# Reworked schedule of the two-layer conditional residual kernel: half-width first batch, split start-up loads, deferred last output group and a borrowed PSUM bank

A Trainium2 kernel in raw Bass, reviewed for correctness before it was run.

## The reference

~~~python
import numpy as np
import jax
import jax.numpy as jnp
def _softmax(x, axis=-1):
    return jax.nn.softmax(x, axis=axis)
def _gelu(x):
    return jax.nn.gelu(x, approximate=True)
def _silu(x):
    return jax.nn.silu(x)
def _sigmoid(x):
    return jax.nn.sigmoid(x)
def _layernorm(x, axis=-1, eps=1e-05):
    m = jnp.mean(x, axis=axis, keepdims=True)
    v = jnp.var(x, axis=axis, keepdims=True)
    return (x - m) / jnp.sqrt(v + eps)
def _scatter_add(tgt, idx, src, axis=0):
    return tgt.at[idx].add(src)
def _segment_sum(src, seg, n):
    return jax.ops.segment_sum(src, seg, n)
kernel_name = 'mk_cond_resid_d2_seqx_r4_1578d0'
def setup_inputs(seed: int=0):
    np.random.seed(seed)
    _w = jnp.asarray
    def _rec_inputs():
        import jax
        import jax.numpy as jnp
        _rk = jax.random.key(seed)
        x = 7.22e-05 + 1 * jax.random.normal(jax.random.fold_in(_rk, 1), (8, 256, 1024), jnp.float32)
        _lenS = 256 - jax.random.randint(jax.random.fold_in(_rk, 7), (8,), 0, max(1, 256 // 4) + 1, jnp.int32)
        _lenS2 = 256 - jax.random.randint(jax.random.fold_in(_rk, 8), (8,), 0, max(1, 256 // 4) + 1, jnp.int32)
        condB_coeff = 0.00219231 + 0.0100837 * jax.random.normal(jax.random.fold_in(_rk, 11), (8,), jnp.float32)
        itok_B_0_23 = jax.random.randint(jax.random.fold_in(_rk, 13), (8,), 0, 24, jnp.int32)
        _validS = jnp.arange(256)[None, :] < _lenS[:, None]
        _validS2 = jnp.arange(256)[None, :] < _lenS2[:, None]
        _causal = jnp.tril(jnp.ones((256, 256), dtype=bool))
        mask_Bx4096x4096_ik1 = jnp.where(jnp.ones((8, 1024, 1024), dtype=bool), 1, 0).astype(jnp.int32)
        return (x, condB_coeff, itok_B_0_23, mask_Bx4096x4096_ik1)
    x, condB_coeff, itok_B_0_23, mask_Bx4096x4096_ik1 = _rec_inputs()
    def _L0_cond_setup():
        import jax, jax.numpy as jnp
        import numpy as np
        B, S, D_IN, D_OUT = (4, 128, 1024, 1024)
        key = jax.random.key(seed)
        k1, k2, k3, k4, k5 = jax.random.split(key, 5)
        hidden_states = jax.random.normal(k1, (B, S, D_IN), dtype=jnp.float32)
        W = jax.random.normal(k2, (D_OUT, D_IN), dtype=jnp.float32) * 0.02
        b = jax.random.normal(k3, (D_OUT,), dtype=jnp.float32) * 0.02
        coeff = jax.random.normal(k4, (B,), dtype=jnp.float32) * 0.01
        mask = jax.random.randint(k5, (B, D_IN, D_OUT), 0, 2, dtype=jnp.int32)
        return {'hidden_states': hidden_states, 'W': W, 'b': b, 'coeff': coeff, 'mask': mask}
    _L0_cond_all = _L0_cond_setup()
    _L0_cond_in = {k: v for k, v in _L0_cond_all.items() if k in ('W', 'b')}
    del _L0_cond_all
    def _L1_cond_setup():
        import jax, jax.numpy as jnp
        import numpy as np
        R = 16
        ALPHA = 32
        SCALING = ALPHA / R
        SLOTS = 32
        IN_F = 1024
        OUT_F = 1024
        B, T = (8, 256)
        key = jax.random.key(seed)
        k1, k2, k3, k4, k5, k6 = jax.random.split(key, 6)
        x = jax.random.normal(k1, (B, T, IN_F), dtype=jnp.float32)
        adapter_mapping = jax.random.randint(k2, (B,), 0, SLOTS, dtype=jnp.int32)
        W = jax.random.normal(k3, (OUT_F, IN_F), dtype=jnp.float32) * 0.02
        b = jax.random.normal(k4, (OUT_F,), dtype=jnp.float32) * 0.02
        lora_As = jax.random.normal(k5, (SLOTS, IN_F, R), dtype=jnp.float32) * 0.02
        lora_Bs = jax.random.normal(k6, (SLOTS, R, OUT_F), dtype=jnp.float32) * 0.02
        return {'x': x, 'adapter_mapping': adapter_mapping, 'W': W, 'b': b, 'lora_As': lora_As, 'lora_Bs': lora_Bs}
    _L1_cond_all = _L1_cond_setup()
    _L1_cond_in = {k: v for k, v in _L1_cond_all.items() if k in ('W', 'b', 'lora_As', 'lora_Bs')}
    del _L1_cond_all
    return {'x': x, 'condB_coeff': condB_coeff, 'itok_B_0_23': itok_B_0_23, 'mask_Bx4096x4096_ik1': mask_Bx4096x4096_ik1, 'L0_cond_W': _L0_cond_in['W'], 'L0_cond_b': _L0_cond_in['b'], 'L1_cond_W': _L1_cond_in['W'], 'L1_cond_b': _L1_cond_in['b'], 'L1_cond_lora_As': _L1_cond_in['lora_As'], 'L1_cond_lora_Bs': _L1_cond_in['lora_Bs']}
def reference(x, condB_coeff, itok_B_0_23, mask_Bx4096x4096_ik1, L0_cond_W, L0_cond_b, L1_cond_W, L1_cond_b, L1_cond_lora_As, L1_cond_lora_Bs):
    import jax
    import jax.numpy as jnp
    def _L0_cond_ref(hidden_states, W, b, coeff, mask):
        import jax, jax.numpy as jnp
        import numpy as np
        B, S, D_IN, D_OUT = (4, 128, 1024, 1024)
        output = jnp.einsum('bsi,oi->bso', hidden_states, W) + b
        sign = (2 * mask - 1).astype(hidden_states.dtype)
        diff = jnp.einsum('bsi,bio->bso', hidden_states, sign)
        return output + diff * coeff[:, None, None]
    def _L1_cond_ref(x, adapter_mapping, W, b, lora_As, lora_Bs):
        import jax, jax.numpy as jnp
        import numpy as np
        R = 16
        ALPHA = 32
        SCALING = ALPHA / R
        SLOTS = 32
        IN_F = 1024
        OUT_F = 1024
        B, T = (8, 256)
        base_out = jnp.einsum('bti,oi->bto', x, W) + b
        A = lora_As[adapter_mapping]
        Bm = lora_Bs[adapter_mapping]
        lora_h = jnp.einsum('bti,bir->btr', x, A)
        lora_out = jnp.einsum('btr,bro->bto', lora_h, Bm)
        return base_out + lora_out * SCALING
    x = x + _L0_cond_ref(x, L0_cond_W, L0_cond_b, condB_coeff, mask_Bx4096x4096_ik1)
    x = x + _L1_cond_ref(x, itok_B_0_23, L1_cond_W, L1_cond_b, L1_cond_lora_As, L1_cond_lora_Bs)
    return x
_drawn_inputs = setup_inputs
def setup_inputs(seed=0):
    import zlib
    import numpy as np
    out = dict(_drawn_inputs(seed))
    spreads = {}
    factors = {'L0_cond_b': 3.411, 'L1_cond_b': 4.716}
    for name, (base, spread) in spreads.items():
        noise = np.random.default_rng([zlib.crc32(name.encode()), seed]).standard_normal(out[name].shape)
        drawn = base * np.exp(spread * noise) if base else spread * noise
        out[name] = jnp.asarray(drawn.astype(out[name].dtype))
    for name, factor in factors.items():
        out[name] = (out[name] * factor).astype(out[name].dtype)
    return out
~~~

## The kernel before

This version passed the check below.

~~~python
from contextlib import ExitStack
import concourse.bass as bass
from concourse import mybir
ALU = mybir.AluOpType
ACT = mybir.ActivationFunctionType
F32 = mybir.dt.float32
F32R = mybir.dt.float32r
I32 = mybir.dt.int32
P = 128
BANK = 512
RING = 4
SCALING = 2.0
def cond_residual_two_layers(nc, x, coeff, slot_ids, mask, w0, b0, w1, b1, lora_a, lora_b, out):
    NB, _, KT, T = x.shape
    D = KT * P
    SLOTS, _, _, R = lora_a.shape
    ST = T // P
    PAIR = BANK // T
    XG = KT // PAIR
    NG = 3
    EDGES = (0, 352, 696, R + D)
    LR = 4 * R
    KS = LR + 2
    assert PAIR == 2 and ST == 2 and XG == 4 and LR == 64 and KT == 2 * RING and NB > 2
    with ExitStack() as ctx:
        def sb(name, shape, dt):
            return ctx.enter_context(nc.sbuf_tensor(name, shape, dt))
        def sem(name):
            return ctx.enter_context(nc.semaphore(name))
        ident = sb("ident", [P, P], F32)
        coeff_all = sb("coeff_all", [P, NB], F32)
        coeff_two = sb("coeff_two", [P, NB], F32)
        coeff_neg = sb("coeff_neg", [P, NB], F32)
        ids = sb("ids", [1, NB], I32)
        b0_cols = sb("b0_cols", [P, KT], F32)
        w0_t = sb("w0_t", [P, KT, D], F32)
        w1_hi = sb("w1_hi", [P, KT, R + D], F32R)
        w1_lo = sb("w1_lo", [P, KT, R + D], F32R)
        ring = sb("ring", [P, RING, D], I32)
        sums = ring[:].bitcast(F32)
        wc_hi = sb("wc_hi", [P, RING, D], F32R)
        wc_lo = sb("wc_lo", [P, RING, D], F32R)
        x_raw = sb("x_raw", [P, KT, T], F32)
        x_two = sb("x_two", [P, KT, 2, T], F32R)
        y_two = sb("y_two", [P, 2, 2, KT, T], F32R)
        a_raw = sb("a_raw", [P, KT, R], F32)
        b_raw = sb("b_raw", [P, D], F32)
        b_stack = sb("b_stack", [P, D], F32R)
        h_rows = sb("h_rows", [P, ST, KS], F32R)
        h_stack = sb("h_stack", [KS, T], F32R)
        z_rows = sb("z_rows", [P, ST, D], F32)
        y_ps = [ctx.enter_context(nc.psum_tensor(f"y_ps{j}", [P, BANK], F32)) for j in range(XG)]
        z_ps = [ctx.enter_context(nc.psum_tensor(f"z_ps{j}", [P, BANK], F32)) for j in range(NG)]
        t_ps = ctx.enter_context(nc.psum_tensor("t_ps", [P, BANK], F32))
        coeff_in = sem("coeff_in")
        b0_in = sem("b0_in")
        ids_in = sem("ids_in")
        b1_in = sem("b1_in")
        x_in = [sem(f"x_in{g}") for g in range(XG)]
        w0_in = [sem(f"w0_in{k}") for k in range(KT)]
        ring_in = [sem(f"ring_in{j}") for j in range(RING)]
        lora_in = sem("lora_in")
        z_out = [sem(f"z_out{s}") for s in range(ST)]
        ident_zero = sem("ident_zero")
        ident_done = sem("ident_done")
        coeff_done = sem("coeff_done")
        table_used = sem("table_used")
        ones_done = sem("ones_done")
        w0_diag = sem("w0_diag")
        w1_diag = sem("w1_diag")
        b1_done = sem("b1_done")
        lora_hi_done = sem("lora_hi_done")
        lora_lo_done = sem("lora_lo_done")
        w1_hi_done = sem("w1_hi_done")
        w1_lo_done = sem("w1_lo_done")
        x_hi_done = sem("x_hi_done")
        x_lo_done = sem("x_lo_done")
        sum_done = sem("sum_done")
        wc_hi_done = sem("wc_hi_done")
        wc_lo_done = sem("wc_lo_done")
        block_used = sem("block_used")
        y_full = sem("y_full")
        y_hi_done = sem("y_hi_done")
        y_lo_done = sem("y_lo_done")
        h_full = sem("h_full")
        h_hi_done = sem("h_hi_done")
        h_lo_done = sem("h_lo_done")
        ht_ps = sem("ht_ps")
        h_stacked = sem("h_stacked")
        z_full = sem("z_full")
        z_done = sem("z_done")
        out_v = out.rearrange("b (s p) n -> b s p n", p=P)
        mask_v = mask.rearrange("b (k p) o -> b k p o", p=P)
        def mask_entry(b, k):
            return KT * b + k + (KT if b > 0 else 0)
        def w1_entry(k):
            return KT + k
        def need(eng, s, n):
            if n > 0:
                eng.wait_ge(s, n)
        def ring_filled(eng, e):
            eng.wait_ge(ring_in[e % RING], 16 * (e // RING + 1))
        def block_read(eng, b, k):
            if k < 0:
                b, k = b - 1, k + KT
            if b < 0:
                return
            if k == KT - 1:
                eng.wait_ge(y_full, XG * (b + 1))
            else:
                eng.wait_ge(block_used, (KT - 1) * b + k + 1)
        block = ctx.enter_context(nc.Block())
        @block.sync
        def _(sp):
            def ring_free(e):
                e -= RING
                if e < 0:
                    return
                if e < KT:
                    sp.wait_ge(wc_lo_done, e + 1)
                elif e < 2 * KT:
                    sp.wait_ge(w1_lo_done, e - KT + 1)
                else:
                    sp.wait_ge(wc_lo_done, e - KT + 1)
            def load_mask(b, k):
                e = mask_entry(b, k)
                ring_free(e)
                sp.dma_start(ring[:, e % RING, :], mask_v[b, k]).then_inc(ring_in[e % RING], 16)
            def load_w1(k):
                e = w1_entry(k)
                ring_free(e)
                sp.dma_start(sums[:, e % RING, :], w1[k]).then_inc(ring_in[e % RING], 16)
            def load_w0(k):
                sp.dma_start(w0_t[:, k, :], w0[k]).then_inc(w0_in[k], 16)
            def load_x(b, g):
                need(sp, x_lo_done, XG * (b - 1) + g + 1)
                sp.dma_start(x_raw[:, PAIR * g:PAIR * (g + 1), :],
                             x[b, :, PAIR * g:PAIR * (g + 1), :]).then_inc(x_in[g], 16)
            def load_lora(b):
                slot = sp.value_load(ids[0:1, b:b + 1], min_val=0, max_val=SLOTS - 1)
                need(sp, lora_lo_done, 2 * b)
                sp.dma_start(a_raw[:], lora_a[bass.ds(slot, 1)].rearrange("a p k r -> (a p) k r")).then_inc(lora_in, 16)
                for j in range(4):
                    sp.dma_start(b_raw[j * R:(j + 1) * R, :],
                                 lora_b[bass.ds(slot, 1)].rearrange("a r o -> (a r) o")).then_inc(lora_in, 16)
            for k in range(KT):
                load_w0(k)
                load_mask(0, k)
                if k % PAIR == 0:
                    load_x(0, k // PAIR)
            sp.wait_ge(ids_in, 16)
            load_lora(0)
            for k in range(KT):
                load_w1(k)
            for b in range(1, NB):
                for g in range(XG):
                    load_x(b, g)
                for k in range(RING):
                    load_mask(b, k)
                load_lora(b)
                for k in range(RING, KT):
                    load_mask(b, k)
        @block.gpsimd
        def _(pool):
            pool.memset(ident[:], 0.0).then_inc(ident_zero, 1)
            pool.wait_ge(ident_zero, 1)
            pool.affine_select(ident[:], ident[:], compare_op=ALU.not_equal, fill=1.0, base=0,
                               pattern=[[-1, P]], channel_multiplier=1).then_inc(ident_done, 1)
            pool.wait_ge(ident_done, 1)
            pool.wait_ge(coeff_in, 16)
            pool.tensor_scalar(coeff_two[:], coeff_all[:], 2.0, None, ALU.mult).then_inc(coeff_done, 1)
            pool.tensor_scalar(coeff_neg[:], coeff_all[:], -1.0, None, ALU.mult).then_inc(coeff_done, 1)
            for k in range(KT):
                pool.wait_ge(w0_in[k], 16)
                blk = w0_t[:, k, k * P:(k + 1) * P]
                pool.tensor_tensor(blk, blk, ident[:], ALU.add).then_inc(w0_diag, 1)
            def lora_low(b):
                pool.wait_ge(lora_hi_done, 2 * (b + 1))
                pool.tensor_tensor(w1_lo[:, :, 0:R], a_raw[:], w1_hi[:, :, 0:R].bitcast(F32),
                                   ALU.subtract).then_inc(lora_lo_done, 1)
                pool.wait_ge(lora_lo_done, 2 * b + 1)
                pool.tensor_tensor(b_stack[2 * R:LR, :], b_raw[2 * R:LR, :],
                                   b_stack[2 * R:LR, :].bitcast(F32), ALU.subtract).then_inc(lora_lo_done, 1)
            pool.wait_ge(w0_diag, KT)
            pool.wait_ge(b1_in, 32)
            pool.tensor_copy(b_stack[LR:KS, :], b_raw[LR:KS, :]).then_inc(b1_done, 1)
            pool.wait_ge(b1_done, 1)
            pool.tensor_tensor(b_stack[LR:KS, :], b_raw[LR:KS, :], b_stack[LR:KS, :].bitcast(F32),
                               ALU.subtract).then_inc(b1_done, 1)
            pool.wait_ge(b1_done, 2)
            pool.tensor_copy(b_stack[LR:LR + 1, :], b_raw[LR:LR + 1, :]).then_inc(b1_done, 1)
            pool.wait_ge(b1_done, 3)
            for k in range(KT):
                e = w1_entry(k)
                ring_filled(pool, e)
                blk = sums[:, e % RING, k * P:(k + 1) * P]
                pool.tensor_tensor(blk, blk, ident[:], ALU.add).then_inc(w1_diag, 1)
            for b in range(NB):
                lora_low(b)
        @block.tensor
        def _(pe):
            def warm_up(n):
                for _ in range(n):
                    pe.transpose(t_ps[:, 0:P], ident[:], ident[:])
            def layer0_high(b, k):
                pe.wait_ge(x_lo_done, XG * b + k // PAIR + 1)
                pe.wait_ge(wc_hi_done, KT * b + k + 1)
                for o in range(KT):
                    if k == 0 and o % PAIR == 0:
                        need(pe, y_lo_done, KT * (b - 1) + o + PAIR)
                    ys = y_ps[o // PAIR][:, (o % PAIR) * T:(o % PAIR + 1) * T]
                    w = wc_hi[:, k % RING, o * P:(o + 1) * P]
                    for n in range(2):
                        pe.matmul(ys, w, x_two[:, k, n, :], start=(k == 0 and o % PAIR == 0 and n == 0),
                                  stop=False, skip_group_check=True)
            def layer0_low(b, k):
                pe.wait_ge(wc_lo_done, KT * b + k + 1)
                for o in range(KT):
                    ys = y_ps[o // PAIR][:, (o % PAIR) * T:(o % PAIR + 1) * T]
                    w = wc_lo[:, k % RING, o * P:(o + 1) * P]
                    ins = pe.matmul(ys, w, x_two[:, k, 0, :], start=False, stop=(k == KT - 1), skip_group_check=True)
                    if k == KT - 1 and o % PAIR == PAIR - 1:
                        ins.then_inc(y_full, 1)
                if k < KT - 1:
                    ins.then_inc(block_used, 1)
            def layer0(b):
                for k in range(KT):
                    layer0_high(b, k)
                    layer0_low(b, k)
            def layer1_group(b, s, g, ks=range(KT)):
                if ks[0] == 0:
                    need(pe, z_done, NG * (ST * b + s - 1) + g + 1)
                    if b == 0 and s == 0 and g == 0:
                        pe.wait_ge(w1_lo_done, KT)
                    if s == 0 and g == 0:
                        pe.wait_ge(lora_lo_done, 2 * (b + 1))
                y_hi, y_lo = y_two[:, b % 2, 0], y_two[:, b % 2, 1]
                for k in ks:
                    if s == 0 and g == 0:
                        pe.wait_ge(y_lo_done, KT * b + k + 1)
                    for n, (ys, w) in enumerate(((y_hi, w1_hi), (y_hi, w1_lo), (y_lo, w1_hi))):
                        ins = pe.matmul(z_ps[g][:, 0:EDGES[g + 1] - EDGES[g]], ys[:, k, s * P:(s + 1) * P],
                                        w[:, k, EDGES[g]:EDGES[g + 1]],
                                        start=(k == 0 and n == 0), stop=(g == 0 and k == KT - 1 and n == 2),
                                        skip_group_check=True)
                if g == 0 and ks[-1] == KT - 1:
                    ins.then_inc(h_full, 1)
            def turn_h(b, s):
                if b == 0 and s == 0:
                    pe.wait_ge(ones_done, 1)
                pe.wait_ge(h_hi_done, 2 * (ST * b + s + 1))
                pe.wait_ge(h_lo_done, 2 * (ST * b + s + 1))
                need(pe, h_stacked, ST * b + s)
                pe.transpose(t_ps[0:KS, 0:P], h_rows[:, s, :].bitcast(F32), ident[:]).then_inc(ht_ps, 1)
            def close_group(b, s, g):
                lo = R if g == 0 else 0
                if b == 0 and s == 0 and g == 0:
                    pe.wait_ge(b1_done, 3)
                if g == 0:
                    pe.wait_ge(h_stacked, ST * b + s + 1)
                pe.matmul(z_ps[g][:, lo:EDGES[g + 1] - EDGES[g]], h_stack[0:KS, s * P:(s + 1) * P],
                          b_stack[0:KS, EDGES[g] + lo - R:EDGES[g + 1] - R],
                          start=False, stop=True, skip_group_check=True).then_inc(z_full, 1)
            def layer1(b):
                for s in range(ST):
                    layer1_group(b, s, 0)
                    layer1_group(b, s, 1, range(KT // 2))
                    turn_h(b, s)
                    layer1_group(b, s, 1, range(KT // 2, KT))
                    close_group(b, s, 0)
                    close_group(b, s, 1)
                    layer1_group(b, s, 2)
                    close_group(b, s, 2)
            pe.wait_ge(ident_done, 1)
            warm_up(30)
            for b in range(NB):
                layer0(b)
                layer1(b)
        @block.scalar
        def _(act):
            def weights_high(b, k):
                act.wait_ge(sum_done, KT * b + k + 1)
                block_read(act, b, k - RING)
                act.activation(wc_hi[:, k % RING, :], sums[:, mask_entry(b, k) % RING, :], ACT.Identity,
                               bias=coeff_neg[:, b:b + 1]).then_inc(wc_hi_done, 1)
            def w1_high(k):
                e = w1_entry(k)
                ring_filled(act, e)
                act.wait_ge(w1_diag, k + 1)
                act.activation(w1_hi[:, k, R:R + D], sums[:, e % RING, :], ACT.Copy).then_inc(w1_hi_done, 1)
            def x_high(b, g):
                act.wait_ge(x_in[g], 16 * (b + 1))
                if b > 0:
                    block_read(act, b - 1, PAIR * g + PAIR - 1)
                act.activation(x_two[:, PAIR * g:PAIR * (g + 1), 0, :], x_raw[:, PAIR * g:PAIR * (g + 1), :],
                               ACT.Copy).then_inc(x_hi_done, 1)
            def y_high(b, g):
                act.wait_ge(y_full, XG * b + g + 1)
                for o in range(PAIR * g, PAIR * (g + 1)):
                    act.activation(y_two[:, b % 2, 0, o, :], y_ps[g][:, (o % PAIR) * T:(o % PAIR + 1) * T],
                                   ACT.Identity, bias=b0_cols[:, o:o + 1]).then_inc(y_hi_done, 1)
            def h_high(b, s):
                act.wait_ge(h_full, ST * b + s + 1)
                for n in (0, 2):
                    act.activation(h_rows[:, s, n * R:(n + 1) * R], z_ps[0][:, 0:R], ACT.Copy,
                                   scale=SCALING).then_inc(h_hi_done, 1)
            def h_copy(b, s):
                act.wait_ge(ht_ps, ST * b + s + 1)
                act.activation(h_stack[:, s * P:(s + 1) * P], t_ps[0:KS, 0:P], ACT.Copy).then_inc(h_stacked, 1)
            def z_copy(b, s, g):
                act.wait_ge(z_full, NG * (ST * b + s) + g + 1)
                if g == 0:
                    need(act, z_out[s], 16 * b)
                lo = R if g == 0 else 0
                act.activation(z_rows[:, s, EDGES[g] + lo - R:EDGES[g + 1] - R],
                               z_ps[g][:, lo:EDGES[g + 1] - EDGES[g]], ACT.Copy).then_inc(z_done, 1)
            def store(b, s, g0=0, g1=NG):
                act.wait_ge(z_done, NG * (ST * b + s) + g1)
                lo, hi = max(EDGES[g0] - R, 0), EDGES[g1] - R
                act.dma_start(out_v[b, s][:, lo:hi], z_rows[:, s, lo:hi]).then_inc(z_out[s], 16)
            def lora_high(b):
                act.wait_ge(lora_in, 16 * 5 * (b + 1))
                need(act, z_full, NG * ST * b)
                act.activation(w1_hi[:, :, 0:R], a_raw[:], ACT.Copy).then_inc(lora_hi_done, 1)
                act.activation(b_stack[0:LR, :], b_raw[0:LR, :], ACT.Copy).then_inc(lora_hi_done, 1)
            act.dma_start(coeff_all[:], coeff).then_inc(coeff_in, 16)
            act.dma_start(ids[:], slot_ids).then_inc(ids_in, 16)
            act.dma_start(b0_cols[:], b0).then_inc(b0_in, 16)
            for j in range(2):
                act.dma_start(b_raw[LR + j:LR + j + 1, :], b1).then_inc(b1_in, 16)
            act.wait_ge(ones_done, 1)
            act.activation(h_rows[:, 0, 0:2], h_rows[:, 0, LR:KS].bitcast(F32), ACT.Identity).then_inc(table_used, 1)
            act.wait_ge(table_used, 1)
            act.wait_ge(coeff_done, 2)
            for k in range(KT):
                if k % PAIR == 0:
                    x_high(0, k // PAIR)
                weights_high(0, k)
            for k in range(RING):
                w1_high(k)
            lora_high(0)
            act.wait_ge(b0_in, 16)
            for g in range(XG):
                y_high(0, g)
            for k in range(RING, KT):
                w1_high(k)
            for b in range(1, NB):
                a = b - 1
                h_high(a, 0)
                x_high(b, 0)
                x_high(b, 1)
                h_copy(a, 0)
                x_high(b, 2)
                x_high(b, 3)
                weights_high(b, 0)
                z_copy(a, 0, 0)
                z_copy(a, 0, 1)
                weights_high(b, 1)
                z_copy(a, 0, 2)
                store(a, 0)
                h_high(a, 1)
                weights_high(b, 2)
                h_copy(a, 1)
                weights_high(b, 3)
                z_copy(a, 1, 0)
                z_copy(a, 1, 1)
                z_copy(a, 1, 2)
                store(a, 1)
                lora_high(b)
                for k in range(RING, KT):
                    weights_high(b, k)
                for g in range(XG):
                    y_high(b, g)
            a = NB - 1
            for s in range(ST):
                h_high(a, s)
                h_copy(a, s)
                z_copy(a, s, 0)
                z_copy(a, s, 1)
                store(a, s, 0, 2)
                z_copy(a, s, 2)
                store(a, s, 2, 3)
            for s in range(ST):
                act.wait_ge(z_out[s], 16 * (NB + 1))
        @block.vector
        def _(dve):
            def weights_sum(b, k):
                e = mask_entry(b, k)
                ring_filled(dve, e)
                if b == 0:
                    dve.wait_ge(w0_diag, k + 1)
                dve.scalar_tensor_tensor(out=sums[:, e % RING, :], in0=ring[:, e % RING, :],
                                         scalar=coeff_two[:, b:b + 1], in1=w0_t[:, k, :],
                                         op0=ALU.mult, op1=ALU.add).then_inc(sum_done, 1)
            def weights_low(b, k):
                dve.wait_ge(wc_hi_done, KT * b + k + 1)
                dve.wait_ge(sum_done, KT * b + k + 1)
                dve.scalar_tensor_tensor(out=wc_lo[:, k % RING, :], in0=sums[:, mask_entry(b, k) % RING, :],
                                         scalar=coeff_neg[:, b:b + 1], in1=wc_hi[:, k % RING, :].bitcast(F32),
                                         op0=ALU.add, op1=ALU.subtract).then_inc(wc_lo_done, 1)
            def step(b, k):
                if k < KT - 1:
                    weights_sum(b, k + 1)
                weights_low(b, k)
            def w1_low(k):
                dve.wait_ge(w1_hi_done, k + 1)
                dve.tensor_tensor(w1_lo[:, k, R:R + D], sums[:, w1_entry(k) % RING, :],
                                  w1_hi[:, k, R:R + D].bitcast(F32), ALU.subtract).then_inc(w1_lo_done, 1)
            def x_low(b, g):
                dve.wait_ge(x_hi_done, XG * b + g + 1)
                dve.tensor_tensor(x_two[:, PAIR * g:PAIR * (g + 1), 1, :], x_raw[:, PAIR * g:PAIR * (g + 1), :],
                                  x_two[:, PAIR * g:PAIR * (g + 1), 0, :].bitcast(F32),
                                  ALU.subtract).then_inc(x_lo_done, 1)
            def y_low(b, g):
                dve.wait_ge(y_hi_done, KT * b + PAIR * (g + 1))
                for o in range(PAIR * g, PAIR * (g + 1)):
                    dve.scalar_tensor_tensor(out=y_two[:, b % 2, 1, o, :],
                                             in0=y_ps[g][:, (o % PAIR) * T:(o % PAIR + 1) * T],
                                             scalar=b0_cols[:, o:o + 1], in1=y_two[:, b % 2, 0, o, :].bitcast(F32),
                                             op0=ALU.add, op1=ALU.subtract).then_inc(y_lo_done, 1)
            def h_low(b, s):
                dve.wait_ge(h_hi_done, 2 * (ST * b + s + 1))
                for n in (1, 3):
                    dve.scalar_tensor_tensor(out=h_rows[:, s, n * R:(n + 1) * R], in0=z_ps[0][:, 0:R], scalar=SCALING,
                                             in1=h_rows[:, s, 0:R].bitcast(F32),
                                             op0=ALU.mult, op1=ALU.subtract).then_inc(h_lo_done, 1)
            dve.memset(h_rows[:, :, LR:KS].bitcast(F32), 1.0).then_inc(ones_done, 1)
            dve.wait_ge(coeff_done, 2)
            weights_sum(0, 0)
            x_low(0, 0)
            for k in range(KT - 1):
                step(0, k)
                if k % PAIR == 0 and k < KT - PAIR:
                    x_low(0, k // PAIR + 1)
            weights_low(0, KT - 1)
            for k in range(RING):
                w1_low(k)
            dve.wait_ge(b0_in, 16)
            for g in range(XG):
                y_low(0, g)
            for k in range(RING, KT):
                w1_low(k)
            for b in range(1, NB):
                a = b - 1
                h_low(a, 0)
                x_low(b, 0)
                x_low(b, 1)
                x_low(b, 2)
                x_low(b, 3)
                weights_sum(b, 0)
                step(b, 0)
                step(b, 1)
                h_low(a, 1)
                for k in range(2, KT):
                    step(b, k)
                for g in range(XG):
                    y_low(b, g)
            for s in range(ST):
                h_low(NB - 1, s)
def kernel(x, condB_coeff, itok_B_0_23, mask_Bx4096x4096_ik1, L0_cond_W, L0_cond_b, L1_cond_W, L1_cond_b,
           L1_cond_lora_As, L1_cond_lora_Bs):
    import numpy as np
    import concourse.bacc as bacc
    from concourse.bass_utils import run_bass_kernel_spmd
    nc = bacc.Bacc("TRN2", target_bir_lowering=False, num_devices=1, dynamic_dma_scratch_size=1024)
    x, w0, w1, la = (np.asarray(a) for a in (x, L0_cond_W, L1_cond_W, L1_cond_lora_As))
    NB, T, D = x.shape
    KT = D // P
    given = {"x": x.reshape(NB, T, KT, P).transpose(0, 3, 2, 1),
             "coeff": np.broadcast_to(np.asarray(condB_coeff), (P, NB)),
             "slot_ids": np.asarray(itok_B_0_23).reshape(1, NB), "mask": mask_Bx4096x4096_ik1,
             "w0": w0.T.reshape(KT, P, D), "b0": np.asarray(L0_cond_b).reshape(KT, P).T,
             "w1": w1.T.reshape(KT, P, D), "b1": np.asarray(L1_cond_b).reshape(1, D),
             "lora_a": la.reshape(la.shape[0], KT, P, la.shape[2]).transpose(0, 2, 1, 3), "lora_b": L1_cond_lora_Bs}
    arrays, args = {}, []
    for name, a in given.items():
        a = np.ascontiguousarray(a)
        arrays[f"in_{name}"] = a
        args.append(nc.dram_tensor(f"in_{name}", a.shape, mybir.dt.from_np(a.dtype), kind="ExternalInput").ap())
    args.append(nc.dram_tensor("out", (NB, T, D), F32, kind="ExternalOutput").ap())
    cond_residual_two_layers(nc, *args)
    result = run_bass_kernel_spmd(nc, [arrays], core_ids=[0])
    return result.results[0]["out"]
~~~

## The change

The change shortens the start-up and keeps the tensor engine fed between batches. Batch 0 builds its layer-0 weights in two 512-column halves, the first loads are split, and most w0 loads move to the scalar queue. Layer 1 of batch 0 runs all three column groups of s=0 k by k, and its (s=1, g=0) group borrows `y_ps[XG - 1]` so it need not wait for `z_ps[0]`. The (s=1, g=2) group of each batch is deferred until after the next batch's layer 0, and the LoRA A and B preparations are separated to match.

~~~diff
--- before.py
+++ after.py
@@ -20,8 +20,10 @@
     NG = 3
     EDGES = (0, 352, 696, R + D)
     LR = 4 * R
     KS = LR + 2
+    HALF = D // 2
+    HT = KT // 2
     assert PAIR == 2 and ST == 2 and XG == 4 and LR == 64 and KT == 2 * RING and NB > 2
     with ExitStack() as ctx:
         def sb(name, shape, dt):
             return ctx.enter_context(nc.sbuf_tensor(name, shape, dt))
@@ -55,8 +57,10 @@
         coeff_in = sem("coeff_in")
         b0_in = sem("b0_in")
         ids_in = sem("ids_in")
         b1_in = sem("b1_in")
+        w0_first = sem("w0_first")
+        mask_first = sem("mask_first")
         x_in = [sem(f"x_in{g}") for g in range(XG)]
         w0_in = [sem(f"w0_in{k}") for k in range(KT)]
         ring_in = [sem(f"ring_in{j}") for j in range(RING)]
         lora_in = sem("lora_in")
@@ -99,8 +103,10 @@
             if n > 0:
                 eng.wait_ge(s, n)
         def ring_filled(eng, e):
             eng.wait_ge(ring_in[e % RING], 16 * (e // RING + 1))
+        def parts(b, k, h=1):
+            return 2 * k + h + 1 if b == 0 else KT * (b + 1) + k + 1
         def block_read(eng, b, k):
             if k < 0:
                 b, k = b - 1, k + KT
             if b < 0:
@@ -108,31 +114,31 @@
             if k == KT - 1:
                 eng.wait_ge(y_full, XG * (b + 1))
             else:
                 eng.wait_ge(block_used, (KT - 1) * b + k + 1)
+        def z_bank(b, s, g):
+            return y_ps[XG - 1] if (b, s, g) == (0, 1, 0) else z_ps[g]
         block = ctx.enter_context(nc.Block())
         @block.sync
         def _(sp):
             def ring_free(e):
                 e -= RING
                 if e < 0:
                     return
                 if e < KT:
-                    sp.wait_ge(wc_lo_done, e + 1)
+                    sp.wait_ge(wc_lo_done, parts(0, e))
                 elif e < 2 * KT:
                     sp.wait_ge(w1_lo_done, e - KT + 1)
                 else:
-                    sp.wait_ge(wc_lo_done, e - KT + 1)
+                    sp.wait_ge(wc_lo_done, parts(1, e - 2 * KT))
             def load_mask(b, k):
                 e = mask_entry(b, k)
                 ring_free(e)
                 sp.dma_start(ring[:, e % RING, :], mask_v[b, k]).then_inc(ring_in[e % RING], 16)
             def load_w1(k):
                 e = w1_entry(k)
                 ring_free(e)
                 sp.dma_start(sums[:, e % RING, :], w1[k]).then_inc(ring_in[e % RING], 16)
-            def load_w0(k):
-                sp.dma_start(w0_t[:, k, :], w0[k]).then_inc(w0_in[k], 16)
             def load_x(b, g):
                 need(sp, x_lo_done, XG * (b - 1) + g + 1)
                 sp.dma_start(x_raw[:, PAIR * g:PAIR * (g + 1), :],
                              x[b, :, PAIR * g:PAIR * (g + 1), :]).then_inc(x_in[g], 16)
@@ -142,16 +148,21 @@
                 sp.dma_start(a_raw[:], lora_a[bass.ds(slot, 1)].rearrange("a p k r -> (a p) k r")).then_inc(lora_in, 16)
                 for j in range(4):
                     sp.dma_start(b_raw[j * R:(j + 1) * R, :],
                                  lora_b[bass.ds(slot, 1)].rearrange("a r o -> (a r) o")).then_inc(lora_in, 16)
-            for k in range(KT):
-                load_w0(k)
+            sp.dma_start(w0_t[:, 0, 0:HALF], w0[0, :, 0:HALF]).then_inc(w0_first, 16)
+            sp.dma_start(ring[:, 0, 0:HALF], mask_v[0, 0][:, 0:HALF]).then_inc(mask_first, 16)
+            sp.dma_start(w0_t[:, 0, HALF:D], w0[0, :, HALF:D]).then_inc(w0_in[0], 16)
+            sp.dma_start(ring[:, 0, HALF:D], mask_v[0, 0][:, HALF:D]).then_inc(ring_in[0], 16)
+            for k in range(1, KT):
                 load_mask(0, k)
-                if k % PAIR == 0:
-                    load_x(0, k // PAIR)
+                if k % PAIR == 1 and k < KT - 1:
+                    load_x(0, k // PAIR + 1)
+            for k in range(RING):
+                load_w1(k)
             sp.wait_ge(ids_in, 16)
             load_lora(0)
-            for k in range(KT):
+            for k in range(RING, KT):
                 load_w1(k)
             for b in range(1, NB):
                 for g in range(XG):
                     load_x(b, g)
@@ -170,9 +181,9 @@
             pool.wait_ge(coeff_in, 16)
             pool.tensor_scalar(coeff_two[:], coeff_all[:], 2.0, None, ALU.mult).then_inc(coeff_done, 1)
             pool.tensor_scalar(coeff_neg[:], coeff_all[:], -1.0, None, ALU.mult).then_inc(coeff_done, 1)
             for k in range(KT):
-                pool.wait_ge(w0_in[k], 16)
+                pool.wait_ge(w0_first if k == 0 else w0_in[k], 16)
                 blk = w0_t[:, k, k * P:(k + 1) * P]
                 pool.tensor_tensor(blk, blk, ident[:], ALU.add).then_inc(w0_diag, 1)
             def lora_low(b):
                 pool.wait_ge(lora_hi_done, 2 * (b + 1))
@@ -203,20 +214,28 @@
                 for _ in range(n):
                     pe.transpose(t_ps[:, 0:P], ident[:], ident[:])
             def layer0_high(b, k):
                 pe.wait_ge(x_lo_done, XG * b + k // PAIR + 1)
-                pe.wait_ge(wc_hi_done, KT * b + k + 1)
+                if b > 0:
+                    pe.wait_ge(wc_hi_done, parts(b, k))
                 for o in range(KT):
+                    if b == 0 and o % HT == 0:
+                        pe.wait_ge(wc_hi_done, parts(b, k, o // HT))
                     if k == 0 and o % PAIR == 0:
                         need(pe, y_lo_done, KT * (b - 1) + o + PAIR)
+                    if b == 1 and k == 0 and o == KT - PAIR:
+                        pe.wait_ge(z_done, NG + 1)
                     ys = y_ps[o // PAIR][:, (o % PAIR) * T:(o % PAIR + 1) * T]
                     w = wc_hi[:, k % RING, o * P:(o + 1) * P]
                     for n in range(2):
                         pe.matmul(ys, w, x_two[:, k, n, :], start=(k == 0 and o % PAIR == 0 and n == 0),
                                   stop=False, skip_group_check=True)
             def layer0_low(b, k):
-                pe.wait_ge(wc_lo_done, KT * b + k + 1)
+                if b > 0:
+                    pe.wait_ge(wc_lo_done, parts(b, k))
                 for o in range(KT):
+                    if b == 0 and o % HT == 0:
+                        pe.wait_ge(wc_lo_done, parts(b, k, o // HT))
                     ys = y_ps[o // PAIR][:, (o % PAIR) * T:(o % PAIR + 1) * T]
                     w = wc_lo[:, k % RING, o * P:(o + 1) * P]
                     ins = pe.matmul(ys, w, x_two[:, k, 0, :], start=False, stop=(k == KT - 1), skip_group_check=True)
                     if k == KT - 1 and o % PAIR == PAIR - 1:
@@ -226,26 +245,34 @@
             def layer0(b):
                 for k in range(KT):
                     layer0_high(b, k)
                     layer0_low(b, k)
+            def products(b, s, g, k):
+                y_hi, y_lo = y_two[:, b % 2, 0], y_two[:, b % 2, 1]
+                for n, (ys, w) in enumerate(((y_hi, w1_hi), (y_hi, w1_lo), (y_lo, w1_hi))):
+                    ins = pe.matmul(z_bank(b, s, g)[:, 0:EDGES[g + 1] - EDGES[g]], ys[:, k, s * P:(s + 1) * P],
+                                    w[:, k, EDGES[g]:EDGES[g + 1]],
+                                    start=(k == 0 and n == 0), stop=(g == 0 and k == KT - 1 and n == 2),
+                                    skip_group_check=True)
+                if g == 0 and k == KT - 1:
+                    ins.then_inc(h_full, 1)
+            def layer1_first():
+                pe.wait_ge(lora_lo_done, 1)
+                for k in range(KT):
+                    pe.wait_ge(w1_lo_done, k + 1)
+                    pe.wait_ge(y_lo_done, k + 1)
+                    for g in range(NG):
+                        products(0, 0, g, k)
             def layer1_group(b, s, g, ks=range(KT)):
                 if ks[0] == 0:
-                    need(pe, z_done, NG * (ST * b + s - 1) + g + 1)
-                    if b == 0 and s == 0 and g == 0:
-                        pe.wait_ge(w1_lo_done, KT)
+                    if (b, s, g) != (0, 1, 0):
+                        need(pe, z_done, NG * (ST * b + s - 1) + g + 1)
                     if s == 0 and g == 0:
-                        pe.wait_ge(lora_lo_done, 2 * (b + 1))
-                y_hi, y_lo = y_two[:, b % 2, 0], y_two[:, b % 2, 1]
+                        pe.wait_ge(lora_lo_done, 2 * b + 1)
                 for k in ks:
                     if s == 0 and g == 0:
                         pe.wait_ge(y_lo_done, KT * b + k + 1)
-                    for n, (ys, w) in enumerate(((y_hi, w1_hi), (y_hi, w1_lo), (y_lo, w1_hi))):
-                        ins = pe.matmul(z_ps[g][:, 0:EDGES[g + 1] - EDGES[g]], ys[:, k, s * P:(s + 1) * P],
-                                        w[:, k, EDGES[g]:EDGES[g + 1]],
-                                        start=(k == 0 and n == 0), stop=(g == 0 and k == KT - 1 and n == 2),
-                                        skip_group_check=True)
-                if g == 0 and ks[-1] == KT - 1:
-                    ins.then_inc(h_full, 1)
+                    products(b, s, g, k)
             def turn_h(b, s):
                 if b == 0 and s == 0:
                     pe.wait_ge(ones_done, 1)
                 pe.wait_ge(h_hi_done, 2 * (ST * b + s + 1))
@@ -257,33 +284,59 @@
                 if b == 0 and s == 0 and g == 0:
                     pe.wait_ge(b1_done, 3)
                 if g == 0:
                     pe.wait_ge(h_stacked, ST * b + s + 1)
-                pe.matmul(z_ps[g][:, lo:EDGES[g + 1] - EDGES[g]], h_stack[0:KS, s * P:(s + 1) * P],
+                    pe.wait_ge(lora_lo_done, 2 * (b + 1))
+                pe.matmul(z_bank(b, s, g)[:, lo:EDGES[g + 1] - EDGES[g]], h_stack[0:KS, s * P:(s + 1) * P],
                           b_stack[0:KS, EDGES[g] + lo - R:EDGES[g + 1] - R],
                           start=False, stop=True, skip_group_check=True).then_inc(z_full, 1)
             def layer1(b):
                 for s in range(ST):
-                    layer1_group(b, s, 0)
-                    layer1_group(b, s, 1, range(KT // 2))
-                    turn_h(b, s)
-                    layer1_group(b, s, 1, range(KT // 2, KT))
-                    close_group(b, s, 0)
-                    close_group(b, s, 1)
-                    layer1_group(b, s, 2)
-                    close_group(b, s, 2)
+                    if b > 0:
+                        layer1_group(b, s, 0)
+                        layer1_group(b, s, 1, range(HT))
+                        turn_h(b, s)
+                        layer1_group(b, s, 1, range(HT, KT))
+                        close_group(b, s, 0)
+                        close_group(b, s, 1)
+                    elif s == 0:
+                        layer1_first()
+                        layer1_group(0, 1, 0, range(HT))
+                        turn_h(0, 0)
+                        layer1_group(0, 1, 0, range(HT, KT))
+                        close_group(0, 0, 0)
+                        close_group(0, 0, 1)
+                    if s == 0 and b > 0:
+                        layer1_group(b, 0, 2)
+                    if s == 0:
+                        close_group(b, 0, 2)
+                    if s == 1 and b == 0:
+                        layer1_group(0, 1, 1, range(HT))
+                        turn_h(0, 1)
+                        layer1_group(0, 1, 1, range(HT, KT))
+                        close_group(0, 1, 0)
+                        close_group(0, 1, 1)
+            def layer1_last(b):
+                layer1_group(b, 1, 2)
+                close_group(b, 1, 2)
             pe.wait_ge(ident_done, 1)
             warm_up(30)
-            for b in range(NB):
+            layer0(0)
+            layer1(0)
+            for b in range(1, NB):
                 layer0(b)
+                layer1_last(b - 1)
                 layer1(b)
+            layer1_last(NB - 1)
         @block.scalar
         def _(act):
             def weights_high(b, k):
-                act.wait_ge(sum_done, KT * b + k + 1)
                 block_read(act, b, k - RING)
-                act.activation(wc_hi[:, k % RING, :], sums[:, mask_entry(b, k) % RING, :], ACT.Identity,
-                               bias=coeff_neg[:, b:b + 1]).then_inc(wc_hi_done, 1)
+                e = mask_entry(b, k)
+                for lo, hi in ((0, HALF), (HALF, D)) if b == 0 else ((0, D),):
+                    act.wait_ge(sum_done, parts(b, k, lo // HALF) if b == 0 else parts(b, k))
+                    act.activation(wc_hi[:, k % RING, lo:hi], sums[:, e % RING, lo:hi], ACT.Identity,
+                                   bias=coeff_neg[:, b:b + 1]).then_inc(wc_hi_done, 1)
             def w1_high(k):
                 e = w1_entry(k)
                 ring_filled(act, e)
                 act.wait_ge(w1_diag, k + 1)
@@ -301,9 +354,9 @@
                                    ACT.Identity, bias=b0_cols[:, o:o + 1]).then_inc(y_hi_done, 1)
             def h_high(b, s):
                 act.wait_ge(h_full, ST * b + s + 1)
                 for n in (0, 2):
-                    act.activation(h_rows[:, s, n * R:(n + 1) * R], z_ps[0][:, 0:R], ACT.Copy,
+                    act.activation(h_rows[:, s, n * R:(n + 1) * R], z_bank(b, s, 0)[:, 0:R], ACT.Copy,
                                    scale=SCALING).then_inc(h_hi_done, 1)
             def h_copy(b, s):
                 act.wait_ge(ht_ps, ST * b + s + 1)
                 act.activation(h_stack[:, s * P:(s + 1) * P], t_ps[0:KS, 0:P], ACT.Copy).then_inc(h_stacked, 1)
@@ -312,92 +365,107 @@
                 if g == 0:
                     need(act, z_out[s], 16 * b)
                 lo = R if g == 0 else 0
                 act.activation(z_rows[:, s, EDGES[g] + lo - R:EDGES[g + 1] - R],
-                               z_ps[g][:, lo:EDGES[g + 1] - EDGES[g]], ACT.Copy).then_inc(z_done, 1)
+                               z_bank(b, s, g)[:, lo:EDGES[g + 1] - EDGES[g]], ACT.Copy).then_inc(z_done, 1)
             def store(b, s, g0=0, g1=NG):
                 act.wait_ge(z_done, NG * (ST * b + s) + g1)
                 lo, hi = max(EDGES[g0] - R, 0), EDGES[g1] - R
                 act.dma_start(out_v[b, s][:, lo:hi], z_rows[:, s, lo:hi]).then_inc(z_out[s], 16)
-            def lora_high(b):
+            def lora_a_high(b):
                 act.wait_ge(lora_in, 16 * 5 * (b + 1))
+                if b > 0:
+                    act.wait_ge(z_full, NG * (ST * b - 1) + 1)
+                act.activation(w1_hi[:, :, 0:R], a_raw[:], ACT.Copy).then_inc(lora_hi_done, 1)
+            def lora_b_high(b):
                 need(act, z_full, NG * ST * b)
-                act.activation(w1_hi[:, :, 0:R], a_raw[:], ACT.Copy).then_inc(lora_hi_done, 1)
                 act.activation(b_stack[0:LR, :], b_raw[0:LR, :], ACT.Copy).then_inc(lora_hi_done, 1)
             act.dma_start(coeff_all[:], coeff).then_inc(coeff_in, 16)
+            act.dma_start(x_raw[:, 0:PAIR, :], x[0, :, 0:PAIR, :]).then_inc(x_in[0], 16)
             act.dma_start(ids[:], slot_ids).then_inc(ids_in, 16)
             act.dma_start(b0_cols[:], b0).then_inc(b0_in, 16)
             for j in range(2):
                 act.dma_start(b_raw[LR + j:LR + j + 1, :], b1).then_inc(b1_in, 16)
+            for k in range(1, KT):
+                act.dma_start(w0_t[:, k, :], w0[k]).then_inc(w0_in[k], 16)
             act.wait_ge(ones_done, 1)
             act.activation(h_rows[:, 0, 0:2], h_rows[:, 0, LR:KS].bitcast(F32), ACT.Identity).then_inc(table_used, 1)
             act.wait_ge(table_used, 1)
             act.wait_ge(coeff_done, 2)
             for k in range(KT):
                 if k % PAIR == 0:
                     x_high(0, k // PAIR)
                 weights_high(0, k)
-            for k in range(RING):
-                w1_high(k)
-            lora_high(0)
+            w1_high(0)
+            w1_high(1)
+            lora_a_high(0)
             act.wait_ge(b0_in, 16)
             for g in range(XG):
                 y_high(0, g)
-            for k in range(RING, KT):
+            for k in range(2, KT):
                 w1_high(k)
-            for b in range(1, NB):
+            lora_b_high(0)
+            for b in range(1, NB + 1):
                 a = b - 1
+                if a > 0:
+                    for g in range(XG):
+                        y_high(a, g)
+                if b < NB:
+                    for g in range(XG):
+                        x_high(b, g)
+                if a > 0:
+                    z_copy(a - 1, 1, 2)
+                    store(a - 1, 1)
+                    lora_b_high(a)
                 h_high(a, 0)
-                x_high(b, 0)
-                x_high(b, 1)
                 h_copy(a, 0)
-                x_high(b, 2)
-                x_high(b, 3)
-                weights_high(b, 0)
+                if b < NB:
+                    weights_high(b, 0)
                 z_copy(a, 0, 0)
                 z_copy(a, 0, 1)
-                weights_high(b, 1)
+                if b < NB:
+                    weights_high(b, 1)
+                    weights_high(b, 2)
                 z_copy(a, 0, 2)
                 store(a, 0)
                 h_high(a, 1)
-                weights_high(b, 2)
+                if b < NB:
+                    weights_high(b, 3)
                 h_copy(a, 1)
-                weights_high(b, 3)
                 z_copy(a, 1, 0)
                 z_copy(a, 1, 1)
-                z_copy(a, 1, 2)
-                store(a, 1)
-                lora_high(b)
-                for k in range(RING, KT):
-                    weights_high(b, k)
-                for g in range(XG):
-                    y_high(b, g)
-            a = NB - 1
+                if b < NB:
+                    lora_a_high(b)
+                    for k in range(RING, KT):
+                        weights_high(b, k)
+            store(NB - 1, 1, 0, 2)
+            z_copy(NB - 1, 1, 2)
+            store(NB - 1, 1, 2, 3)
             for s in range(ST):
-                h_high(a, s)
-                h_copy(a, s)
-                z_copy(a, s, 0)
-                z_copy(a, s, 1)
-                store(a, s, 0, 2)
-                z_copy(a, s, 2)
-                store(a, s, 2, 3)
-            for s in range(ST):
-                act.wait_ge(z_out[s], 16 * (NB + 1))
+                act.wait_ge(z_out[s], 16 * (NB + s))
         @block.vector
         def _(dve):
-            def weights_sum(b, k):
+            def weights_sum(b, k, h=None):
                 e = mask_entry(b, k)
-                ring_filled(dve, e)
-                if b == 0:
+                lo, hi = (0, D) if h is None else (HALF * h, HALF * (h + 1))
+                if (b, k, h) == (0, 0, 0):
+                    dve.wait_ge(mask_first, 16)
+                else:
+                    ring_filled(dve, e)
+                if b == 0 and k // HT == h:
                     dve.wait_ge(w0_diag, k + 1)
-                dve.scalar_tensor_tensor(out=sums[:, e % RING, :], in0=ring[:, e % RING, :],
-                                         scalar=coeff_two[:, b:b + 1], in1=w0_t[:, k, :],
+                elif b == 0:
+                    dve.wait_ge(w0_in[k], 16)
+                dve.scalar_tensor_tensor(out=sums[:, e % RING, lo:hi], in0=ring[:, e % RING, lo:hi],
+                                         scalar=coeff_two[:, b:b + 1], in1=w0_t[:, k, lo:hi],
                                          op0=ALU.mult, op1=ALU.add).then_inc(sum_done, 1)
-            def weights_low(b, k):
-                dve.wait_ge(wc_hi_done, KT * b + k + 1)
-                dve.wait_ge(sum_done, KT * b + k + 1)
-                dve.scalar_tensor_tensor(out=wc_lo[:, k % RING, :], in0=sums[:, mask_entry(b, k) % RING, :],
-                                         scalar=coeff_neg[:, b:b + 1], in1=wc_hi[:, k % RING, :].bitcast(F32),
+            def weights_low(b, k, h=None):
+                lo, hi = (0, D) if h is None else (HALF * h, HALF * (h + 1))
+                n = parts(b, k) if h is None else parts(b, k, h)
+                dve.wait_ge(wc_hi_done, n)
+                dve.wait_ge(sum_done, n)
+                dve.scalar_tensor_tensor(out=wc_lo[:, k % RING, lo:hi], in0=sums[:, mask_entry(b, k) % RING, lo:hi],
+                                         scalar=coeff_neg[:, b:b + 1], in1=wc_hi[:, k % RING, lo:hi].bitcast(F32),
                                          op0=ALU.add, op1=ALU.subtract).then_inc(wc_lo_done, 1)
             def step(b, k):
                 if k < KT - 1:
                     weights_sum(b, k + 1)
@@ -420,42 +488,44 @@
                                              op0=ALU.add, op1=ALU.subtract).then_inc(y_lo_done, 1)
             def h_low(b, s):
                 dve.wait_ge(h_hi_done, 2 * (ST * b + s + 1))
                 for n in (1, 3):
-                    dve.scalar_tensor_tensor(out=h_rows[:, s, n * R:(n + 1) * R], in0=z_ps[0][:, 0:R], scalar=SCALING,
+                    dve.scalar_tensor_tensor(out=h_rows[:, s, n * R:(n + 1) * R], in0=z_bank(b, s, 0)[:, 0:R], scalar=SCALING,
                                              in1=h_rows[:, s, 0:R].bitcast(F32),
                                              op0=ALU.mult, op1=ALU.subtract).then_inc(h_lo_done, 1)
             dve.memset(h_rows[:, :, LR:KS].bitcast(F32), 1.0).then_inc(ones_done, 1)
             dve.wait_ge(coeff_done, 2)
-            weights_sum(0, 0)
-            x_low(0, 0)
-            for k in range(KT - 1):
-                step(0, k)
-                if k % PAIR == 0 and k < KT - PAIR:
-                    x_low(0, k // PAIR + 1)
-            weights_low(0, KT - 1)
-            for k in range(RING):
-                w1_low(k)
+            for k in range(KT):
+                weights_sum(0, k, 0)
+                if k % PAIR == 0:
+                    x_low(0, k // PAIR)
+                weights_sum(0, k, 1)
+                weights_low(0, k, 0)
+                weights_low(0, k, 1)
+            w1_low(0)
+            w1_low(1)
             dve.wait_ge(b0_in, 16)
             for g in range(XG):
                 y_low(0, g)
-            for k in range(RING, KT):
+            for k in range(2, KT):
                 w1_low(k)
             for b in range(1, NB):
                 a = b - 1
+                if a > 0:
+                    for g in range(XG):
+                        y_low(a, g)
+                for g in range(XG):
+                    x_low(b, g)
                 h_low(a, 0)
-                x_low(b, 0)
-                x_low(b, 1)
-                x_low(b, 2)
-                x_low(b, 3)
                 weights_sum(b, 0)
                 step(b, 0)
                 step(b, 1)
+                step(b, 2)
                 h_low(a, 1)
-                for k in range(2, KT):
+                for k in range(3, KT):
                     step(b, k)
-                for g in range(XG):
-                    y_low(b, g)
+            for g in range(XG):
+                y_low(NB - 1, g)
             for s in range(ST):
                 h_low(NB - 1, s)
 def kernel(x, condB_coeff, itok_B_0_23, mask_Bx4096x4096_ik1, L0_cond_W, L0_cond_b, L1_cond_W, L1_cond_b,
            L1_cond_lora_As, L1_cond_lora_Bs):
~~~

## The check

The check is the build for the chip, then a run in the instruction-level simulator with its race detector on. The run must end, and the outputs must be finite and agree with the reference within bounds. The ways it can end:

A. it passes
B. a data race: two accesses to the same memory (SBUF, PSUM or DRAM) that nothing orders, a PSUM bank conflict among them
C. a semaphore race: a wait that different increments can meet, or an increment or clear that is not ordered with a wait and can change what the wait sees
D. deadlock or hang: instructions wait on each other for ever, whether the build finds the cycle, the simulator stops, or the run times out
E. NaN or inf turns up in an output or on the way
F. wrong values: finite, but they differ from the reference by more than the check allows
G. a read of memory that was never written or still holds another tile's data, or an access out of bounds
H. the build refuses the kernel: no space, an operand or instruction that the hardware rules do not allow, or a check of the builder such as low-precision accumulation
I. the chip stops the program with an error

## The review, before the run

**Counters with changed units.** `parts` gives 2k+h+1 for batch 0 and 8(b+1)+k+1 afterwards. `sum_done`, `wc_hi_done` and `wc_lo_done` each rise 16 times in batch 0 and 8 times per later batch, so (1,0) is 17, as computed. In `ring_free`, `parts(1, e - 2 * KT)` equals e+1. For e = 8b+k+8 that is `parts(b, k)`. All users were converted.

**Split first loads.** Entry 0 still adds 16 once to `ring_in[0]`; the other half uses `mask_first`. The identity block of k lies in half k//4. That half waits for `w0_diag`; the other waits for `w0_in[k]`. Pool's k=0 add touches only the half covered by `w0_first`. `x_in[0]` is raised by an ACT DMA, then by SP DMAs. SP's first one waits for `x_lo_done` ≥ 1, which follows `x_high(0,0)`, so the increments are ordered.

**Borrowed bank, the place that deserves least trust.**
- `layer1_group(0,1,0)` has no `z_done` wait. However, `layer1_first` has already waited for `y_lo_done` up to 8, so both readers of `y_ps[3]` are finished.
- `h_high`, `h_low`, `close_group` and `z_copy` all go through `z_bank`.
- Before layer 0 of batch 1 writes the bank, `pe.wait_ge(z_done, NG + 1)` waits for 4, which is z_copy (0,1,0). That copy follows the close, `h_stacked` = 2 and therefore `h_low(0,1)`.
- The o=6 matmul has `start=True`. The Trainium skill's PSUM page says this clears the written bits of the whole bank in the quadrants written, so stale z columns cannot be added to.
- ACT reaches `z_copy(0,1,0)` after only `weights_high(1,0..3)`. Those need layer 0 of batch 0, so there is no cycle.

**Deferred group (b,1,2).**
- Closing order stays (0,0..2), (1,0), (1,1), (1,2), matching ACT's `z_copy` order and the `z_full` counts.
- `group(b+1,0,2)` needs `z_done` = 6b+6. ACT performs that copy before `h_high(b+1,0)`.
- `y_two[:, b%2]` is rewritten by `y_high(b+2)`, after ACT waited for `z_full` = 6(b+1).
- `h_stack` columns for s=1 change only after `turn_h(b+1,1)`, later in PE order.
- `z_rows[:,1]` is stored after `z_copy(a-1,1,2)`. The next `z_copy(a,1,0)` waits for `z_out[1]` ≥ 16a.

**LoRA.**
- `lora_a_high(b)` waits for `z_full` ≥ 6b−2, the close of (b−1,1,0). Only g=0 reads columns 0:R, so the concurrent g=2 read of columns 696:1040 is disjoint.
- `lora_b_high(b)` waits for 6b, covering the last `b_stack` read.
- Pool waits for 2(b+1), so even `w1_lo` waits for `lora_b_high`. For batch 0 that comes after all `w1_high` calls. This delays `layer1_first`, but `w1_high` and `y_high` do not depend on it.
- `load_lora(b)` waits for 2b. That needs `lora_b_high(b-1)`, which precedes any need for masks (b,4..7).
- `close_group` waits for `lora_lo_done` 2(b+1) before it reads `b_stack`.

**Engine order.** DVE's `step(b,2)` needs `weights_high(b,2)`, which ACT issues before `h_high(a,1)`. DVE's `h_low(a,1)` then releases `turn_h`, `h_copy` and the closes. ACT needs `weights_sum(b,3)` for `weights_high(b,3)`; DVE issues it before `h_low(a,1)`. `w1_high(4..7)` needs `w1_lo_done` 1..4, and w1_low(2) and w1_low(3) follow y_low without a cycle.

**Banks in parallel.** ACT and DVE read h from `z_ps[0]` while PE writes `y_ps[3]`, `z_ps[1]` or `z_ps[2]`; for (0, 1) they read it from `y_ps[3]` while PE writes `z_ps[1]`. The skill's PSUM page makes bank × quadrant the unit of collision. DVE waits for both ACT h copies first.

**End.** `z_out[0]` reaches 128 and `z_out[1]` reaches 144, matching `16 * (NB + s)`. `y_low(7)` and both final `h_low` calls are present.

**Shapes and numerics.** No tensor was added. The slices are legal, matmul widths are unchanged, and the products and their hi/lo splits are the same.

Chances: A 87, B 4, C 2, D 3, E 0.5, F 1.5, G 0.5, H 1, I 0.5.

Forecast: A.

## The result

The version passed the check. It also gave the right result on a Trainium2 chip.

## Which parts matter

Each of these was run through the same check:

- the change without its part at lines 120 to 174 (from `sp.wait_ge(wc_lo_done, e + 1)`) of the kernel before: failed with a data race ("RaceCondition: Single-core race (core 0) / WRITE(x_raw) without proper synchronization with prior op WRITE(x_raw) that updates x_in0 to 16, but this WRITE only waited on x_in0 >= 0. Both are SDMA packets (numbered per (queue, engine) ring, over the whole run, in the order their producers registered them): prior is packets on HWDGE queue of Activation (qActDynamicHW) engines 0,1,2,3,4,5,6,7,8,9,10,11,12,13,14,15 (#1 on engine 0); current is packets on HWDGE queue of SP (qSPDynamicHW) engines 0,1,2,3,4,5,6,7,8,9,10,11,12,13,14,15 (#2 on engine 0): differen")

## Why

In one run, one part of the change was left out. The change without its part at lines 120 to 174 of the kernel before failed with a data race on `x_raw`. That part holds the changes to the SP program and to Pool's wait for the w0 loads. Without it, SP still runs `load_x(0, 0)`, while ACT already issues `act.dma_start(x_raw[:, 0:PAIR, :], x[0, :, 0:PAIR, :]).then_inc(x_in[0], 16)`. `need(sp, x_lo_done, XG * (b - 1) + g + 1)` asks for 4·(−1)+1 = −3 there, so it waits for nothing. The tool names ACT's queue as the prior writer and SP's as the current one, with "only waited on x_in0 >= 0".

In the full change SP's batch-0 loop loads only groups 1 to 3. SP's first write of group 0 is `load_x(1, 0)`, which waits for `x_lo_done` ≥ 1. That count follows `x_low(0, 0)`, which follows `x_high(0, 0)`, which waited for `x_in[0]`. The chain orders both the bytes and the increments. The restored part would also load w0 twice for k = 1 to 7 and never raise `mask_first`; the race came first, so those effects were not run.

The rest is shown by the code and the pass.

- **Split loads.** The first halves use `w0_first` and `mask_first`, so `ring_in[0]` and `w0_in[0]` gain 16 once for the first block. If both mask halves raised `ring_in[0]`, the wait for 32 on entry 4 could be met one load early (not run).
- **Counter units.** `return 2 * k + h + 1 if b == 0 else KT * (b + 1) + k + 1` gives 16 at the end of batch 0 and 17 for (1, 0). An old `KT * b + k + 1` would give 9 for (1, 0), already met during batch 0 (not run).
- **Borrowed bank, going in.** Group (0, 1, 0) writes `y_ps[XG - 1]` after `layer1_first` has waited for `y_lo_done` up to 8, so ACT and DVE have finished reading the layer-0 sums.
- **Borrowed bank, coming out.** `pe.wait_ge(z_done, NG + 1)` waits for 4, the copy of (0, 1, 0). The usual `y_lo_done` wait says nothing about that copy. Without the new line, layer 0 of batch 1 could write over the z group (not run). The `start=True` at o = 6 clears the bank's bits, so o = 7 overwrites stale columns 256 to 351.
- **Deferred group (b, 1, 2).** It closes before anything of layer 1 of b + 1, so `z_full` keeps the order of the `z_copy` calls. `lora_b_high(b)` waits for 6b, after the last read of `b_stack`. `lora_a_high(b)` waits for 6b − 2, and the late group reads columns 696 to 1039, not 0:R.
- **Engine order.** `weights_sum(b, 3)` lies in `step(b, 2)`, ahead of `h_low(a, 1)`. ACT's `weights_high(b, 3)` precedes `h_copy(a, 1)`. With `h_low(a, 1)` moved ahead of `step(b, 2)` there is no evident cycle either.
- **End.** `z_out[0]` gets 8 stores and `z_out[1]` gets 9, against `16 * (NB + s)` = 128 and 144.

The evidence does not settle whether each single wait is needed, since only one part was removed. No timing is shown, so whether the new schedule is faster stays open.

## On a chip

This version also gave the right result on a Trainium2 chip, so the pass carried over in that run. The Trainium skill's "PSUM — Partial Sum Buffer" page says that a collision in one bank and quadrant can give wrong data near the edge of the overlap even without an error being raised. For the borrowed bank the code orders the accesses by the waits counted above; nothing shown says how many chip runs were made.

## The review in hindsight

The forecast of A was right. The deciding step was to follow every changed counter and reused buffer to a wait with a number: `parts(1, 0)` = 17, `z_done` = 4 for the borrowed bank, `z_full` = 6b − 2 and 6b for the LoRA rewrites.

The review also checked the exact place that the part-removed run later hit: "`x_in[0]` is raised by an ACT DMA, then by SP DMAs. SP's first one waits for `x_lo_done` ≥ 1". That run shows what happens when SP's batch-0 load of group 0 is still there.

One sentence is too narrow: "ACT reaches `z_copy(0,1,0)` after only `weights_high(1,0..3)`." Before that copy ACT also runs `x_high(1, 0..3)`, both `h_high` and `h_copy` calls, the three copies of s = 0 and a store. The conclusion stands, because the PE work these need lies in `layer0(0)` and `layer1(0)`, ahead of `layer0(1)` in PE order.

## What to carry to other kernels

When a load moves from one queue to another, check that the old queue no longer issues it, and that the next write to the same buffer on the old queue waits for the readers of the moved one. The run with the SP part left out failed on the first of these, with two queues writing `x_raw` and raising one semaphore. When work is split in halves, recount every wait on the affected semaphores. When a buffer is borrowed, check that its next ordinary user waits for something that follows all of the borrower's readers, on every engine.
